# A change to a kernel

A Trainium2 kernel in Tile. Each change is traced through the code before it is run; then its result is given, and at the end why.

## The kernel

This version passes the check below.

~~~python
from contextlib import ExitStack
import concourse.bass as bass
import concourse.tile as tile
from concourse import mybir
from concourse.bass import ts
from concourse.masks import make_identity
from concourse._compat import with_exitstack
F32 = mybir.dt.float32
F32R = mybir.dt.float32r
AF = mybir.ActivationFunctionType
ALU = mybir.AluOpType
AX = mybir.AxisListType
PSUM = bass.MemoryType.PSUM
P = 128
LN_EPS = 1e-5
Q_EPS = 1e-6
CLAMP_LO = 1e-8
CLAMP_HI = 1.0 - 1e-8
@with_exitstack
def kernel_body(
    ctx: ExitStack,
    tc: tile.TileContext,
    x: bass.AP,
    gru_wT: bass.AP,
    gru_b: bass.AP,
    fus_wT: bass.AP,
    fus_b: bass.AP,
    gamma: bass.AP,
    beta: bass.AP,
    fc_wT: bass.AP,
    ffn_ln_w: bass.AP,
    ffn_ln_b: bass.AP,
    proj_wT: bass.AP,
    out: bass.AP,
):
    nc = tc.nc
    B, S, H = x.shape
    L = gru_wT.shape[0]
    F = fc_wT.shape[1]
    NC_ = H // P
    NT = S // P
    NF = F // P
    NQ = F // 512
    NP_ = NF // NC_
    TOK = 12
    const = ctx.enter_context(tc.tile_pool(name="const", bufs=1))
    small = ctx.enter_context(tc.tile_pool(name="small", bufs=8))
    wpool = ctx.enter_context(tc.tile_pool(name="wts", bufs=1))
    hp = ctx.enter_context(tc.tile_pool(name="h", bufs=6))
    dram = ctx.enter_context(tc.tile_pool(name="x1", bufs=1, space=bass.MemoryType.DRAM))
    rec = ExitStack()
    ctx.push(rec)
    fusp = rec.enter_context(tc.tile_pool(name="fus", bufs=1))
    tokp = rec.enter_context(tc.tile_pool(name="tok", bufs=TOK))
    xsp = rec.enter_context(tc.tile_pool(name="xs", bufs=9))
    stgp = rec.enter_context(tc.tile_pool(name="stg", bufs=4))
    x1 = [[dram.tile([P, H], F32, tag=f"x1_{b}_{t}", name=f"x1_{b}_{t}") for t in range(NT)] for b in range(B)]
    gw = [wpool.tile([P, NC_, H], F32, tag=f"w{l}", name=f"gw{l}") for l in range(L)]
    xs = {}
    def load_x(use, b, t, queue):
        xs[use, b, t] = xsp.tile([P, H], F32, tag="xs", name=f"x{use}_{b}_{t}")
        queue.dma_start(out=xs[use, b, t], in_=x[b, ts(t, P), :])
    def load_gw(l, queue):
        queue.dma_start(out=gw[l], in_=gru_wT[l].rearrange("(c p) h -> p c h", p=P))
    gb = const.tile([P, L, NC_], F32, name="gb")
    gam = const.tile([P, NC_], F32, name="gam")
    bet = const.tile([P, NC_], F32, name="bet")
    fb = const.tile([P, H], F32, name="fb")
    lnw = const.tile([P, NF], F32, name="lnw")
    lnb = const.tile([P, NF], F32, name="lnb")
    warm = const.tile([P, 1], F32, name="warm")
    nc.vector.memset(warm, 0.0)
    for t in range(0, NT, 2):
        load_x("n", 0, t, nc.sync)
        load_x("n", 0, t + 1, nc.scalar)
    load_gw(0, nc.scalar)
    nc.sync.dma_start(out=gb, in_=gru_b)
    for t in range(NT):
        load_x("n", 1, t, nc.sync)
    nc.sync.dma_start(out=gam, in_=gamma)
    nc.sync.dma_start(out=bet, in_=beta)
    fw = fusp.tile([P, 2 * NC_, H], F32, name="fw")
    nc.sync.dma_start(out=fb, in_=fus_b.broadcast_to([P, H]))
    nc.sync.dma_start(out=fw, in_=fus_wT.rearrange("(c p) h -> p c h", p=P))
    for l in range(1, L):
        load_gw(l, nc.sync)
    nc.sync.dma_start(out=lnw, in_=ffn_ln_w)
    nc.sync.dma_start(out=lnb, in_=ffn_ln_b)
    ident = const.tile([P, P], F32, name="ident")
    make_identity(nc, ident)
    ones = const.tile([P, P], F32, name="ones")
    nc.vector.memset(ones, 1.0)
    mhalf = const.tile([P, 1], F32, name="mhalf")
    nc.vector.memset(mhalf, -0.5)
    ngb = const.tile([P, L, NC_], F32, name="ngb")
    def stats(parts, name, rs=None):
        st = small.tile([P, NQ, 6], F32, tag="st", name=f"st_{name}")
        for i, p in enumerate(parts):
            nc.vector.bn_stats(st[:, i, :], p)
        mv = small.tile([P, 2], F32, tag="mv", name=f"mv_{name}")
        nc.vector.bn_aggr(mv, st[:, : len(parts), :].rearrange("p n s -> p (n s)"))
        ve = small.tile([P, 1], F32, tag="ve", name=f"ve_{name}")
        nc.vector.tensor_scalar(ve, mv[:, 1:2], LN_EPS, None, ALU.add)
        if rs is None:
            rs = small.tile([P, 1], F32, tag="rs", name=f"rs_{name}")
        nc.gpsimd.tensor_tensor(rs, ve, mhalf, ALU.pow)
        return mv[:, 0:1], rs
    def normalise(dst, src, mu_rs):
        nc.vector.tensor_scalar(dst, src, mu_rs[0], mu_rs[1], ALU.subtract, ALU.mult)
    def ternary(dst, w, hi_lo):
        nc.vector.tensor_scalar(dst, w, hi_lo[1], None, ALU.is_lt)
        nc.vector.scalar_tensor_tensor(dst, w, hi_lo[0], dst.bitcast(F32), ALU.is_gt, ALU.subtract)
    def fc_part(i):
        return fc_wT[ts(i % NC_, P), ts(i // NC_, 512)]
    def proj_part(i):
        return proj_wT[ts(i, P), :]
    NW = NQ * NC_
    fcq, pwq = [], []
    with rec, tc.manual_schedule():
        zp = rec.enter_context(tc.tile_pool(name="z", bufs=18))
        gp = rec.enter_context(tc.tile_pool(name="gate", bufs=3))
        ps_u = rec.enter_context(tc.tile_pool(name="ps_u", bufs=3, space=PSUM))
        ps_t = rec.enter_context(tc.tile_pool(name="ps_t", bufs=3, space=PSUM))
        ps_f = rec.enter_context(tc.tile_pool(name="ps_f", bufs=2, space=PSUM))
        nc.scalar.activation(warm, warm, AF.Sigmoid)
        now = [0]
        state = {}
        xT = {}
        rsv = {}
        turns, backs = [], []
        held = [0]
        class Tokens(list):
            def append(self, tile_):
                super().append(tile_)
                self.at = now[0] + 1
        def ready(at):
            if isinstance(at, Tokens):
                return len(at) == NT and at.at <= now[0]
            return at <= now[0] and held[0] < TOK
        def shares(cap_t, cap_b):
            mid, last = [], []
            for q, cap in ((turns, cap_t), (backs, cap_b)):
                for _ in range(cap):
                    if not q or not ready(q[0][0]):
                        break
                    take(q, mid, last)
            return mid, last
        left = {}
        def queue(q, key, at, go):
            left[key] = left.get(key, 0) + 1
            q.append((at, key, go))
        def take(q, mid, last):
            _, key, go = q.pop(0)
            left[key] -= 1
            m, e = go()
            if m is not None:
                mid.append(m)
            last.append(e)
        def need(*keys):
            while any(left.get(k) for k in keys):
                slot(None, 2, 2)
        def tokens(source, tok, rs, name):
            def go():
                src = source()
                mu, r = stats([src], name, rs)
                if tok is None:
                    return None, lambda: None
                nmr = small.tile([P, 1], F32, tag="nmr", name=f"nmr_{name}")
                held[0] += 1
                def mid():
                    nc.vector.scalar_tensor_tensor(nmr, mu, -1.0, r, ALU.mult, ALU.mult)
                def last():
                    tile_ = tokp.tile([P, H], F32, tag="tok", name=f"tok_{name}")
                    nc.scalar.activation(tile_, src, AF.Identity, bias=nmr, scale=r)
                    tok.append(tile_)
                return mid, last
            return go
        def turned(zs, t, name):
            def source():
                pt = ps_t.tile([P, H], F32, tag="pt", name=f"pt_{name}")
                for c in range(NC_):
                    nc.tensor.transpose(pt[:, ts(c, P)], zs[c][:, ts(t, P)], ident)
                return pt
            return source
        def back(toks, dst, c, affine, name):
            def go():
                pf = ps_f.tile([P, S], F32, tag="pf", name=f"pf_{name}")
                for t in range(NT):
                    nc.tensor.transpose(pf[:, ts(t, P)], toks[t][:, ts(c, P)], ident)
                if c == NC_ - 1:
                    held[0] -= NT
                def last():
                    if affine:
                        nc.scalar.activation(
                            dst()[:, c, :], pf, AF.Identity,
                            bias=bet[:, c : c + 1], scale=gam[:, c : c + 1],
                        )
                    else:
                        nc.scalar.copy(dst()[:, c, :], pf)
                return None, last
            return go
        def norm(s, zs, tag):
            toks, at = Tokens(), now[0]
            def dst():
                if s not in state:
                    state[s] = hp.tile([P, NC_, S], F32, tag="h", name=f"h_{s[0]}{s[1]}")
                return state[s]
            for t in range(NT):
                queue(turns, s, at + 2, tokens(turned(zs, t, f"{tag}_{t}"), toks, None, f"{tag}_{t}"))
            for c in range(NC_):
                queue(backs, s, toks, back(toks, dst, c, True, f"{tag}_{c}"))
        def norm_last(s, tag):
            rsv[s] = small.tile([P, NT], F32, tag="rsv", name=f"rsv_{tag}")
            zs = [state[s][:, c, :] for c in range(NC_)]
            for t in range(NT):
                queue(turns, s, now[0] + 2, tokens(turned(zs, t, f"{tag}_{t}"), None, rsv[s][:, t : t + 1], f"{tag}_{t}"))
        def norm_x(b, at, gap):
            toks = Tokens()
            def dst():
                if b not in xT:
                    xT[b] = hp.tile([P, NC_, S], F32, tag="h", name=f"xT_{b}")
                return xT[b]
            for t in range(NT):
                queue(xturns, b, at + gap * t, tokens(lambda t=t: xs["n", b, t], toks, None, f"x{b}_{t}"))
            for c in range(NC_):
                queue(xbacks, b, toks, back(toks, dst, c, False, f"x{b}_{c}"))
        xturns, xbacks = [], []
        def x_shares():
            mid, last = [], []
            for q in (xturns, xbacks):
                if q and ready(q[0][0]):
                    take(q, mid, last)
            return mid, last
        pace = [2]
        extra = []
        def slot(work=None, cap_t=1, cap_b=1):
            end = work() if work is not None else None
            mid, last = shares(cap_t, cap_b)
            m, e = x_shares()
            if end is not None:
                end(mid + m)
            else:
                for f in mid + m:
                    f()
            for f in last + e:
                f()
            if extra and now[0] % pace[0] == 0:
                extra.pop(0)()
            now[0] += 1
        def gates(h, l, o, name, scans):
            def work():
                u = ps_u.tile([P, S], F32, tag="u", name=f"u_{name}")
                for c in range(NC_):
                    nc.tensor.matmul(
                        u, lhsT=gw[l][:, c, ts(o, P)], rhs=h[:, c, :],
                        start=(c == 0), stop=(c == NC_ - 1),
                    )
                z = zp.tile([P, S], F32, tag="z", name=f"z_{name}")
                t = gp.tile([P, S], F32, tag="t", name=f"t_{name}")
                a = gp.tile([P, S], F32, tag="a", name=f"a_{name}")
                nc.scalar.activation(a, u, AF.Sigmoid, bias=ngb[:, l, o : o + 1], scale=-1.0)
                nc.scalar.activation(z, u, AF.Sigmoid, bias=gb[:, l, o : o + 1])
                nc.scalar.activation(t, u, AF.Tanh, bias=gb[:, l, o : o + 1])
                def end(mid):
                    nc.vector.tensor_scalar(a, a, CLAMP_HI, CLAMP_LO, ALU.min, ALU.max)
                    nc.vector.tensor_tensor(z, z, t, ALU.mult)
                    for f in mid:
                        f()
                    scans(a, z)
                return end
            return work
        def scan(dst, a, z, backward):
            d = slice(None, None, -1) if backward else slice(None)
            nc.vector.tensor_tensor_scan(dst[:, d], a[:, d], z[:, d], 0.0, ALU.mult, ALU.add)
        def first_layer(b, cap=1):
            need(b)
            zf, zb = [], []
            h = xT[b]
            for o in range(NC_):
                def scans(a, z, o=o):
                    f = zp.tile([P, S], F32, tag="z", name=f"zf_{b}_{o}")
                    scan(f, a, z, False)
                    scan(z, a, z, True)
                    zf.append(f)
                    zb.append(z)
                slot(gates(h, 0, o, f"{b}_0_{o}", scans), cap, cap)
            state[b, 0] = xT.pop(b)
            now[0] -= 1
            norm((b, 0), zf, f"{b}0_0")
            norm((b, 1), zb, f"{b}1_0")
            now[0] += 1
        def layer(s, l, cap=1):
            need(s)
            zs = []
            h = state[s]
            for o in range(NC_):
                def scans(a, z, o=o):
                    scan(z, a, z, s[1] == 1)
                    zs.append(z)
                    if l < L - 1:
                        nc.vector.tensor_tensor(z, z, h[:, o, :], ALU.add)
                    elif o == NC_ - 1:
                        for c in range(NC_):
                            nc.vector.tensor_tensor(h[:, c, :], zs[c], h[:, c, :], ALU.add)
                slot(gates(h, l, o, f"{s[0]}{s[1]}_{l}_{o}", scans), cap, cap)
            now[0] -= 1
            if l < L - 1:
                norm(s, zs, f"{s[0]}{s[1]}_{l}")
            else:
                norm_last(s, f"{s[0]}{s[1]}_{l}")
            now[0] += 1
        def fusion(b):
            need((b, 0), (b, 1))
            hs = [state.pop((b, 0)), state.pop((b, 1))]
            rs = [rsv.pop((b, 0)), rsv.pop((b, 1))]
            for t in range(NT):
                def work(t=t):
                    xt = xs["f", b, t]
                    nc.vector.tensor_tensor(xt, xt, fb, ALU.add)
                    pus = []
                    for d in range(2):
                        pu = ps_u.tile([P, H], F32, tag="u", name=f"pu_{b}_{t}_{d}")
                        for c in range(NC_):
                            nc.tensor.matmul(
                                pu, lhsT=hs[d][:, c, ts(t, P)], rhs=fw[:, d * NC_ + c, :],
                                start=(c == 0), stop=(c == NC_ - 1),
                            )
                        pus.append(pu)
                    def end(mid):
                        for f in mid:
                            f()
                        for d in range(2):
                            nc.vector.scalar_tensor_tensor(
                                xt, pus[d], rs[d][:, t : t + 1], xt, ALU.mult, ALU.add
                            )
                        nc.sync.dma_start(out=x1[b][t], in_=xt)
                    return end
                slot(work, 2, 2)
        sums = {n: const.tile([P, NW], F32, name=f"sums_{n}") for n in ("fc", "pw")}
        limits = {}
        def staged(part, i, name):
            w = stgp.tile([P, 512], F32, tag="stg", name=f"{name}_{i}")
            nc.sync.dma_start(out=w, in_=part(i))
            return w
        def absolute(part, i, name):
            w = staged(part, i, f"{name}a")
            nc.scalar.activation(w, w, AF.Abs, accum_out=sums[name][:, i : i + 1])
        def total(name):
            tot = const.tile([P, 1], F32, name=f"tot_{name}")
            nc.vector.tensor_reduce(tot, sums[name], AX.X, ALU.add)
            return tot
        def threshold(name, tot):
            pth = ps_u.tile([P, 512], F32, tag="u", name=f"pth_{name}")
            nc.tensor.matmul(pth[:, 0:1], lhsT=ones, rhs=tot, start=True, stop=True)
            absmean = const.tile([P, 1], F32, name=f"absmean_{name}")
            nc.vector.tensor_scalar(absmean, pth[:, 0:1], 1.0 / (H * F), Q_EPS, ALU.mult, ALU.add)
            hi = const.tile([P, 1], F32, name=f"hi_{name}")
            nc.vector.tensor_scalar(hi, absmean, 0.5, None, ALU.mult)
            lo = const.tile([P, 1], F32, name=f"lo_{name}")
            nc.vector.tensor_scalar(lo, absmean, -0.5, None, ALU.mult)
            limits[name] = (hi, lo)
        def quantised(made, part, i, name, new):
            if i % NC_ == 0:
                made.append(new(i // NC_))
            w = staged(part, i, f"{name}b")
            ternary(made[-1][:, i % NC_, :], w, limits[name])
        def new_fc(i):
            return wpool.tile([P, NC_, 512], F32R, tag=f"w{i}", name=f"fcq{i}")
        def new_pw(i):
            return hp.tile([P, NP_, 512], F32R, tag="h", name=f"pwq{i}")
        def fold_beta():
            pb = ps_u.tile([P, H], F32, tag="u", name="pb")
            for k in range(2 * NC_):
                c = k % NC_
                nc.tensor.matmul(
                    pb, lhsT=bet[:, c : c + 1].broadcast_to([P, P]), rhs=fw[:, k, :],
                    start=(k == 0), stop=(k == 2 * NC_ - 1),
                )
            def end(mid):
                for f in mid:
                    f()
                nc.vector.tensor_tensor(fb, pb, fb, ALU.add)
                for k in range(2 * NC_):
                    c = k % NC_
                    nc.vector.tensor_scalar(fw[:, k, :], fw[:, k, :], gam[:, c : c + 1], None, ALU.mult)
            return end
        def fold_mean(d):
            pm = ps_u.tile([P, H], F32, tag="u", name=f"pm_{d}")
            for c in range(NC_):
                nc.tensor.matmul(
                    pm, lhsT=ones, rhs=fw[:, d * NC_ + c, :], start=(c == 0), stop=(c == NC_ - 1),
                )
            def end(mid):
                for f in mid:
                    f()
                for c in range(NC_):
                    w = fw[:, d * NC_ + c, :]
                    nc.vector.scalar_tensor_tensor(w, pm, -1.0 / H, w, ALU.mult, ALU.add)
            return end
        def load_pair(use, b):
            for t in range(NT):
                load_x(use, b, t, nc.sync)
        def freed(l):
            for i in range(l * NC_, (l + 1) * NC_):
                extra.append(lambda i=i: quantised(fcq, fc_part, i, "fc", new_fc))
            if l < 2:
                for i in range(l * NC_, (l + 1) * NC_):
                    extra.append(lambda i=i: quantised(pwq, proj_part, i, "pw", new_pw))
        def start_x(b):
            srcs = [xs["n", b, t] for t in range(NT)]
            found = [stats([s], f"x{b}_{t}") for t, s in enumerate(srcs)]
            toks = Tokens()
            for t in range(NT):
                tile_ = tokp.tile([P, H], F32, tag="tok", name=f"tok_x{b}_{t}")
                if t == NT - 1:
                    normalise(tile_, srcs[t], found[t])
                else:
                    nmr = small.tile([P, 1], F32, tag="nmr", name=f"nmr_x{b}_{t}")
                    nc.vector.scalar_tensor_tensor(nmr, found[t][0], -1.0, found[t][1], ALU.mult, ALU.mult)
                    nc.scalar.activation(tile_, srcs[t], AF.Identity, bias=nmr, scale=found[t][1])
                toks.append(tile_)
            held[0] += NT
            xT[b] = hp.tile([P, NC_, S], F32, tag="h", name=f"xT_{b}")
            return [back(toks, lambda: xT[b], c, False, f"x{b}_{c}") for c in range(NC_)]
        for go in start_x(0):
            go()[1]()
        for go in start_x(1):
            queue(xbacks, 1, 0, go)
        nc.vector.tensor_scalar(ngb, gb, -1.0, None, ALU.mult)
        first_layer(0)
        first_layer(1, 2)
        slot(fold_beta, 2, 2)
        for b in range(0, B, 2):
            last_pair = b + 2 == B
            if b == 0:
                for name, part in (("fc", fc_part), ("pw", proj_part)):
                    for i in range(NW):
                        extra.append(lambda n=name, p=part, i=i: absolute(p, i, n))
                    tots = []
                    extra.append(lambda n=name, tots=tots: tots.append(total(n)))
                    extra.append(lambda n=name, tots=tots: threshold(n, tots[0]))
            for l in range(1, L):
                if last_pair:
                    pace[0] = 1
                    freed(l - 1)
                for s in ((b, 0), (b, 1), (b + 1, 0), (b + 1, 1)):
                    if l == L - 1 and not last_pair and s[1] == 0:
                        norm_x(s[0] + 2, now[0], 1)
                    if l == L - 2 and not last_pair and s[1] == 1:
                        load_pair("n", s[0] + 2)
                    layer(s, l, 2 if s[0] == 0 and l == 1 else 1)
                    if s[0] == 1 and l == 1:
                        slot(lambda d=s[1]: fold_mean(d))
            if last_pair:
                freed(L - 1)
            load_pair("f", b)
            if not last_pair:
                first_layer(b + 2)
            load_pair("f", b + 1)
            fusion(b)
            if not last_pair:
                first_layer(b + 3)
            fusion(b + 1)
        while extra:
            extra.pop(0)()
        for i in range(2 * NC_, NW):
            quantised(pwq, proj_part, i, "pw", new_pw)
    xpool = ctx.enter_context(tc.tile_pool(name="xres", bufs=3))
    pwp = ctx.enter_context(tc.tile_pool(name="rows", bufs=1))
    xres = {}
    tokp = ctx.enter_context(tc.tile_pool(name="ytok", bufs=4))
    ypool = ctx.enter_context(tc.tile_pool(name="y", bufs=2))
    gpool = ctx.enter_context(tc.tile_pool(name="g", bufs=2))
    accp = ctx.enter_context(tc.tile_pool(name="acc", bufs=1))
    ps_h = ctx.enter_context(tc.tile_pool(name="ps_h", bufs=2, space=PSUM))
    ps_x = ctx.enter_context(tc.tile_pool(name="ps_x", bufs=2, space=PSUM))
    ps_o = ctx.enter_context(tc.tile_pool(name="ps_o", bufs=1, space=PSUM))
    parts = []
    for v, name in ((lnw, "lnw"), (lnb, "lnb")):
        hi = const.tile([P, NF], F32R, name=f"{name}_hi")
        lo = const.tile([P, NF], F32R, name=f"{name}_lo")
        nc.vector.tensor_copy(hi, v)
        nc.vector.tensor_tensor(lo, v, hi.bitcast(F32), ALU.subtract)
        parts.append((hi, lo))
    def block_in(b):
        xres[b] = xpool.tile([P, NT, H], F32, tag="x1", name=f"xr{b}")
        for t in range(NT):
            nc.sync.dma_start(out=xres[b][:, t, :], in_=x1[b][t])
        srcs = [xres[b][:, t, :] for t in range(NT)]
        found = [stats([s], f"y{b}_{t}") for t, s in enumerate(srcs)]
        toks = []
        for t in range(NT):
            tok = tokp.tile([P, H], F32, tag="tok", name=f"ytok_{b}_{t}")
            normalise(tok, srcs[t], found[t])
            toks.append(tok)
        hi = ypool.tile([P, NC_, S], F32R, tag="yhi", name=f"yhi_{b}")
        lo = ypool.tile([P, NC_, S], F32R, tag="ylo", name=f"ylo_{b}")
        for c in range(NC_):
            px = ps_x.tile([P, S], F32, tag="px", name=f"py_{b}_{c}")
            for t in range(NT):
                nc.tensor.transpose(px[:, ts(t, P)], toks[t][:, ts(c, P)], ident)
            nc.scalar.copy(hi[:, c, :], px)
            nc.vector.tensor_tensor(lo[:, c, :], px, hi.bitcast(F32)[:, c, :], ALU.subtract)
        return hi, lo
    ys = {0: block_in(0), 1: block_in(1)}
    rows = []
    for (hi, lo), name in zip(parts, ("c1", "c2")):
        pc = ps_x.tile([P, H], F32, tag="px", name=f"p_{name}")
        for k in range(NF):
            for i, part in enumerate((hi, lo)):
                nc.tensor.matmul(
                    pc, lhsT=part[:, k : k + 1].broadcast_to([P, P]), rhs=pwq[k // NP_][:, k % NP_, :],
                    start=(k == 0 and i == 0), stop=(k == NF - 1 and i == 1),
                )
        row = pwp.tile([P, H], F32, tag=name, name=name)
        nc.scalar.copy(row, pc)
        rows.append(row)
    c1, c2 = rows
    def ffn(b):
        yhi, ylo = ys.pop(b)
        for t in range(NT):
            xt = xres[b][:, t, :]
            nc.gpsimd.tensor_tensor(xt, xt, c2, ALU.add)
        po = [ps_o.tile([P, H], F32, tag=f"po{t}", name=f"po_{b}_{t}") for t in range(NT)]
        acc = accp.tile([P, S], F32, tag="acc", name=f"acc_{b}")
        acc2 = accp.tile([P, S], F32, tag="acc2", name=f"acc2_{b}")
        def fc(k):
            ph = ps_h.tile([P, S], F32, tag="ph", name=f"ph_{b}_{k}")
            for c in range(NC_):
                w = fcq[k // NP_][:, c, ts(k % NP_, P)]
                nc.tensor.matmul(ph, lhsT=w, rhs=yhi[:, c, :], start=(c == 0), stop=False)
                nc.tensor.matmul(ph, lhsT=w, rhs=ylo[:, c, :], start=False, stop=(c == NC_ - 1))
            g = gpool.tile([P, S], F32, tag="g", name=f"g_{b}_{k}")
            nc.scalar.activation(g, ph, AF.Gelu)
            ghi = gpool.tile([P, S], F32R, tag="ghi", name=f"ghi_{b}_{k}")
            nc.scalar.activation(ghi, g, AF.Copy, scale=lnw[:, k : k + 1])
            sq = gpool.tile([P, S], F32, tag="sq", name=f"sq_{b}_{k}")
            nc.scalar.activation(sq, g, AF.Square)
            glo = gpool.tile([P, S], F32R, tag="glo", name=f"glo_{b}_{k}")
            nc.vector.scalar_tensor_tensor(
                glo, g, lnw[:, k : k + 1], ghi.bitcast(F32), ALU.mult, ALU.subtract
            )
            return g, sq, ghi, glo
        prev = None
        for k in range(NF + 1):
            cur = fc(k) if k < NF else None
            if prev is not None:
                g, sq, ghi, glo = prev
                kp = k - 1
                for t in range(NT):
                    for i, part in enumerate((ghi, glo)):
                        nc.tensor.matmul(
                            po[t], lhsT=part[:, ts(t, P)], rhs=pwq[kp // NP_][:, kp % NP_, :],
                            start=(kp == 0 and i == 0), stop=(kp == NF - 1 and i == 1),
                        )
                if kp == 0:
                    first = (g, sq)
                elif kp == 1:
                    nc.vector.tensor_tensor(acc, first[0], g, ALU.add)
                    nc.vector.tensor_tensor(acc2, first[1], sq, ALU.add)
                else:
                    nc.vector.tensor_tensor(acc, acc, g, ALU.add)
                    nc.vector.tensor_tensor(acc2, acc2, sq, ALU.add)
            prev = cur
        pst = ps_x.tile([P, 512], F32, tag="px", name=f"pst_{b}")
        for t in range(NT):
            for i, v in enumerate((acc, acc2)):
                nc.tensor.matmul(
                    pst[:, 2 * t + i : 2 * t + i + 1], lhsT=v[:, ts(t, P)], rhs=ones[:, 0:1],
                    start=True, stop=True,
                )
        sums = small.tile([P, NT, 2], F32, tag="sums", name=f"sums_{b}")
        nc.vector.tensor_scalar(
            sums, pst[:, 0 : 2 * NT].rearrange("p (t i) -> p t i", i=2), 1.0 / F, None, ALU.mult
        )
        nmu = small.tile([P, NT], F32, tag="nmu", name=f"nmu_{b}")
        nc.vector.tensor_scalar(nmu, sums[:, :, 0], -1.0, None, ALU.mult)
        var = small.tile([P, NT], F32, tag="var", name=f"var_{b}")
        nc.vector.tensor_tensor(var, nmu, sums[:, :, 0], ALU.mult)
        nc.vector.tensor_tensor(var, var, sums[:, :, 1], ALU.add)
        nc.vector.tensor_scalar(var, var, 0.0, LN_EPS, ALU.max, ALU.add)
        rsg = small.tile([P, NT], F32, tag="rsg", name=f"rsg_{b}")
        nc.gpsimd.tensor_tensor(rsg, var, mhalf.broadcast_to([P, NT]), ALU.pow)
        for t in range(NT):
            xt = xres[b][:, t, :]
            cen = gpool.tile([P, H], F32, tag="sq", name=f"cen_{b}_{t}")
            nc.vector.scalar_tensor_tensor(cen, c1, nmu[:, t : t + 1], po[t], ALU.mult, ALU.add)
            nc.vector.scalar_tensor_tensor(xt, cen, rsg[:, t : t + 1], xt, ALU.mult, ALU.add)
            nc.sync.dma_start(out=out[b, ts(t, P), :], in_=xt)
    for b in range(B):
        ffn(b)
        if b + 2 < B:
            ys[b + 2] = block_in(b + 2)
def kernel(**inputs):
    import numpy as _np
    import concourse.bacc as _bacc
    import concourse.tile as _tile
    from concourse.bass_utils import run_bass_kernel_spmd as _run
    L = 4
    def cols(v):
        return v.reshape(-1, P).T
    x = _np.asarray(inputs["x"])
    cond = _np.asarray(inputs["cond_1024"])[:L]
    laid = {
        "x": x,
        "gru_wT": _np.asarray(inputs["ctx_1024"])[:L].transpose(0, 2, 1),
        "gru_b": cond.reshape(L, -1, P).transpose(2, 0, 1),
        "fus_wT": _np.asarray(inputs["L0_xcond_fusion_W"]).T,
        "fus_b": _np.asarray(inputs["L0_xcond_fusion_b"]).reshape(1, -1),
        "gamma": cols(_np.asarray(inputs["L0_xcond_ln_gamma"])),
        "beta": cols(_np.asarray(inputs["L0_xcond_ln_beta"])),
        "fc_wT": _np.asarray(inputs["L0_ffn_W_fc"]).T,
        "ffn_ln_w": cols(_np.asarray(inputs["L0_ffn_ln_w"])),
        "ffn_ln_b": cols(_np.asarray(inputs["L0_ffn_ln_b"])),
        "proj_wT": _np.asarray(inputs["L0_ffn_W_proj"]).T,
    }
    nc = _bacc.Bacc("TRN2", target_bir_lowering=False, num_devices=1)
    arrays, args = {}, []
    for name, a in laid.items():
        a = _np.ascontiguousarray(a)
        arrays[f"in_{name}_dram"] = a
        args.append(
            nc.dram_tensor(f"in_{name}_dram", a.shape, mybir.dt.from_np(a.dtype), kind="ExternalInput").ap()
        )
    args.append(nc.dram_tensor("out_0_dram", x.shape, F32, kind="ExternalOutput").ap())
    with _tile.TileContext(nc) as tc:
        kernel_body(tc, *args)
    r = _run(nc, [arrays], core_ids=[0])
    return r.results[0]["out_0_dram"]
~~~

## The check

Each version is built for the chip and then run in the instruction-level simulator with its race detector on. The run must end, and the outputs must be finite and agree with the reference within bounds. A version can fail by a data race, a semaphore race, a deadlock, NaN or inf, wrong values, a read of memory that it has not written, or a refusal by the build. The simulator fills memory that was never written with NaN and refuses most reads of bytes that still belong to an earlier tile. Tile gives a tile its slot at its first write; tiles of one tag take their slots in the order in which the code first writes them, while other ready work may be reordered; a deadlock over slots is found when the kernel is built. The race detector takes semaphore waits and drains, with what follows from them, as order. Queue order serves between TensorE's matmuls and transposes, except in the row-tile case below; on another engine it does not order a compute instruction's write after an earlier compute instruction's read, whatever the distance. It also counts as data races, when nothing orders them, two engines on one PSUM bank and 32-partition quadrant, reads included; two matmuls from different row tiles of one tiling mode into one bank and quadrant; and two Pool instructions in which different Q7 cores both read or both write the same 16 partitions, the cores being counted from each operand's start partition. A wait on an engine's compute instruction covers its earlier compute instructions. Most reads of SBUF or PSUM bytes last written under another tensor's name are refused, padding included.

## Change 1, to the kernel above

~~~diff
--- before.py
+++ after.py
@@ -48,11 +48,13 @@
     wpool = ctx.enter_context(tc.tile_pool(name="wts", bufs=1))
     hp = ctx.enter_context(tc.tile_pool(name="h", bufs=6))
     dram = ctx.enter_context(tc.tile_pool(name="x1", bufs=1, space=bass.MemoryType.DRAM))
+    tokp = ctx.enter_context(tc.tile_pool(name="tok", bufs=TOK))
+    xsp = ctx.enter_context(tc.tile_pool(name="xs", bufs=9))
+    zp = ctx.enter_context(tc.tile_pool(name="z", bufs=16))
+    ps_f = ctx.enter_context(tc.tile_pool(name="ps_f", bufs=2, space=PSUM))
     rec = ExitStack()
     ctx.push(rec)
     fusp = rec.enter_context(tc.tile_pool(name="fus", bufs=1))
-    tokp = rec.enter_context(tc.tile_pool(name="tok", bufs=TOK))
-    xsp = rec.enter_context(tc.tile_pool(name="xs", bufs=9))
     stgp = rec.enter_context(tc.tile_pool(name="stg", bufs=4))
     x1 = [[dram.tile([P, H], F32, tag=f"x1_{b}_{t}", name=f"x1_{b}_{t}") for t in range(NT)] for b in range(B)]
     gw = [wpool.tile([P, NC_, H], F32, tag=f"w{l}", name=f"gw{l}") for l in range(L)]
@@ -114,14 +116,28 @@
         return fc_wT[ts(i % NC_, P), ts(i // NC_, 512)]
     def proj_part(i):
         return proj_wT[ts(i, P), :]
+    def load_y(b):
+        for t in range(NT):
+            xs["y", b, t] = xsp.tile([P, H], F32, tag="xs", name=f"xy_{b}_{t}")
+            nc.sync.dma_start(out=xs["y", b, t], in_=x1[b][t])
+    ys = {}
+    def y_chunk(b, toks, c, px):
+        for t in range(NT):
+            nc.tensor.transpose(px[:, ts(t, P)], toks[t][:, ts(c, P)], ident)
+        def split():
+            hi = zp.tile([P, S], F32R, tag="z", name=f"yhi_{b}_{c}")
+            lo = zp.tile([P, S], F32R, tag="z", name=f"ylo_{b}_{c}")
+            nc.scalar.copy(hi, px)
+            nc.vector.tensor_tensor(lo, px, hi.bitcast(F32), ALU.subtract)
+            ys.setdefault(b, []).append((hi, lo))
+        return split
     NW = NQ * NC_
     fcq, pwq = [], []
-    with rec, tc.manual_schedule():
-        zp = rec.enter_context(tc.tile_pool(name="z", bufs=18))
+    ctx.enter_context(tc.manual_schedule())
+    with rec:
         gp = rec.enter_context(tc.tile_pool(name="gate", bufs=3))
         ps_u = rec.enter_context(tc.tile_pool(name="ps_u", bufs=3, space=PSUM))
         ps_t = rec.enter_context(tc.tile_pool(name="ps_t", bufs=3, space=PSUM))
-        ps_f = rec.enter_context(tc.tile_pool(name="ps_f", bufs=2, space=PSUM))
         nc.scalar.activation(warm, warm, AF.Sigmoid)
         now = [0]
         state = {}
@@ -224,6 +240,20 @@
                 queue(xturns, b, at + gap * t, tokens(lambda t=t: xs["n", b, t], toks, None, f"x{b}_{t}"))
             for c in range(NC_):
                 queue(xbacks, b, toks, back(toks, dst, c, False, f"x{b}_{c}"))
+        def norm_y(b):
+            toks = Tokens()
+            def turn_back(c):
+                def go():
+                    pf = ps_f.tile([P, S], F32, tag="pf", name=f"py_{b}_{c}")
+                    last = y_chunk(b, toks, c, pf)
+                    if c == NC_ - 1:
+                        held[0] -= NT
+                    return None, last
+                return go
+            for t in range(NT):
+                queue(xturns, ("y", b), 0, tokens(lambda t=t: xs["y", b, t], toks, None, f"y{b}_{t}"))
+            for c in range(NC_):
+                queue(xbacks, ("y", b), toks, turn_back(c))
         xturns, xbacks = [], []
         def x_shares():
             mid, last = [], []
@@ -448,6 +478,10 @@
                         norm_x(s[0] + 2, now[0], 1)
                     if l == L - 2 and not last_pair and s[1] == 1:
                         load_pair("n", s[0] + 2)
+                    if last_pair and s == (b, 1) and l == L - 2:
+                        load_y(0)
+                    if last_pair and s == (b, 0) and l == L - 1:
+                        norm_y(0)
                     layer(s, l, 2 if s[0] == 0 and l == 1 else 1)
                     if s[0] == 1 and l == 1:
                         slot(lambda d=s[1]: fold_mean(d))
@@ -456,141 +490,164 @@
             load_pair("f", b)
             if not last_pair:
                 first_layer(b + 2)
-            load_pair("f", b + 1)
-            fusion(b)
-            if not last_pair:
+            if last_pair:
+                fusion(b)
+                load_pair("f", b + 1)
+            else:
+                load_pair("f", b + 1)
+                fusion(b)
                 first_layer(b + 3)
+            if last_pair:
+                for i in range(2 * NC_, 3 * NC_):
+                    extra.append(lambda i=i: quantised(pwq, proj_part, i, "pw", new_pw))
             fusion(b + 1)
         while extra:
             extra.pop(0)()
-        for i in range(2 * NC_, NW):
+        for i in range(3 * NC_, NW):
             quantised(pwq, proj_part, i, "pw", new_pw)
-    xpool = ctx.enter_context(tc.tile_pool(name="xres", bufs=3))
-    pwp = ctx.enter_context(tc.tile_pool(name="rows", bufs=1))
-    xres = {}
-    tokp = ctx.enter_context(tc.tile_pool(name="ytok", bufs=4))
-    ypool = ctx.enter_context(tc.tile_pool(name="y", bufs=2))
-    gpool = ctx.enter_context(tc.tile_pool(name="g", bufs=2))
-    accp = ctx.enter_context(tc.tile_pool(name="acc", bufs=1))
-    ps_h = ctx.enter_context(tc.tile_pool(name="ps_h", bufs=2, space=PSUM))
-    ps_x = ctx.enter_context(tc.tile_pool(name="ps_x", bufs=2, space=PSUM))
-    ps_o = ctx.enter_context(tc.tile_pool(name="ps_o", bufs=1, space=PSUM))
-    parts = []
-    for v, name in ((lnw, "lnw"), (lnb, "lnb")):
-        hi = const.tile([P, NF], F32R, name=f"{name}_hi")
-        lo = const.tile([P, NF], F32R, name=f"{name}_lo")
-        nc.vector.tensor_copy(hi, v)
-        nc.vector.tensor_tensor(lo, v, hi.bitcast(F32), ALU.subtract)
-        parts.append((hi, lo))
-    def block_in(b):
-        xres[b] = xpool.tile([P, NT, H], F32, tag="x1", name=f"xr{b}")
+    gpool = ctx.enter_context(tc.tile_pool(name="g", bufs=3, reuse_waits="tile"))
+    partp = ctx.enter_context(tc.tile_pool(name="parts", bufs=4, reuse_waits="tile"))
+    accp = ctx.enter_context(tc.tile_pool(name="acc", bufs=1, reuse_waits="tile"))
+    ps_x = ctx.enter_context(tc.tile_pool(name="ps_x", bufs=2, space=PSUM, reuse_waits="tile"))
+    ps_o = ctx.enter_context(tc.tile_pool(name="ps_o", bufs=1, space=PSUM, reuse_waits="tile"))
+    LAG = 2
+    comb = hp.tile([P, NF, 4, 32], F32R, tag="h", name="comb")
+    for i, v in enumerate((lnw, lnb)):
+        v = v.unsqueeze(2).broadcast_to([P, NF, 32])
+        nc.vector.tensor_copy(comb[:, :, 2 * i, :], v)
+        nc.vector.tensor_tensor(comb[:, :, 2 * i + 1, :], v, comb[:, :, 2 * i, :].bitcast(F32), ALU.subtract)
+    pick = []
+    for i in range(2):
+        s = const.tile([P, P], F32, name=f"pick{i}")
+        nc.vector.memset(s, 0.0)
+        for j in range(2):
+            r = 64 * i + 32 * j
+            nc.vector.memset(s[r : r + 1, :], 1.0)
+        pick.append(s)
+    rows = {}
+    def row_piece(i):
+        if i < NC_:
+            if i == 0:
+                rows["p"] = ps_x.tile([P, H], F32, tag="px", name="prow")
+            for k in range(i * NP_, (i + 1) * NP_):
+                nc.tensor.matmul(
+                    rows["p"], lhsT=comb[:, k, :, :].rearrange("p i r -> p (i r)"),
+                    rhs=pwq[k // NP_][:, k % NP_, :], start=(k == 0), stop=(k == NF - 1),
+                )
+        elif i == NC_:
+            rows["s"] = tokp.tile([P, H], F32, tag="tok", name="srow")
+            nc.scalar.copy(rows["s"], rows["p"])
+        else:
+            j = i - NC_ - 1
+            pr = ps_x.tile([P, H], F32, tag="px", name=f"prow{j}")
+            nc.tensor.matmul(pr, lhsT=pick[j], rhs=rows["s"], start=True, stop=True)
+            rows[j] = accp.tile([P, H], F32, tag=f"row{j}", name=f"row{j}")
+            nc.scalar.copy(rows[j], pr)
+    acc, po, first, stat = {}, {}, {}, {}
+    def fc(b, k):
+        ph = ps_f.tile([P, S], F32, tag="pf", name=f"ph_{b}_{k}")
+        for c in range(NC_):
+            w = fcq[k // NP_][:, c, ts(k % NP_, P)]
+            for i in range(2):
+                nc.tensor.matmul(
+                    ph, lhsT=w, rhs=ys[b][c][i], start=(c == 0 and i == 0), stop=(c == NC_ - 1 and i == 1),
+                )
+        g = gpool.tile([P, S], F32, tag="g", name=f"g_{b}_{k}")
+        nc.scalar.activation(g, ph, AF.Gelu)
+        sq = gpool.tile([P, S], F32, tag="sq", name=f"sq_{b}_{k}")
+        nc.scalar.activation(sq, g, AF.Square)
+        ghi = partp.tile([P, S], F32R, tag="ghi", name=f"ghi_{b}_{k}")
+        nc.scalar.activation(ghi, g, AF.Copy, scale=lnw[:, k : k + 1])
+        if k == 0:
+            first[b] = (g, sq)
+        else:
+            if k == 1:
+                acc[b] = [accp.tile([P, S], F32, tag=f"acc{i}", name=f"acc{i}_{b}") for i in range(2)]
+            for i, v in enumerate((g, sq)):
+                nc.vector.tensor_tensor(acc[b][i], first[b][i] if k == 1 else acc[b][i], v, ALU.add)
+        glo = partp.tile([P, S], F32R, tag="glo", name=f"glo_{b}_{k}")
+        nc.vector.scalar_tensor_tensor(
+            glo, g, lnw[:, k : k + 1], ghi.bitcast(F32), ALU.mult, ALU.subtract
+        )
+        return ghi, glo
+    def proj(b, k, *parts):
+        if k == 0:
+            po[b] = [ps_o.tile([P, H], F32, tag=f"po{t}", name=f"po_{b}_{t}") for t in range(NT)]
         for t in range(NT):
-            nc.sync.dma_start(out=xres[b][:, t, :], in_=x1[b][t])
-        srcs = [xres[b][:, t, :] for t in range(NT)]
-        found = [stats([s], f"y{b}_{t}") for t, s in enumerate(srcs)]
-        toks = []
-        for t in range(NT):
-            tok = tokp.tile([P, H], F32, tag="tok", name=f"ytok_{b}_{t}")
-            normalise(tok, srcs[t], found[t])
-            toks.append(tok)
-        hi = ypool.tile([P, NC_, S], F32R, tag="yhi", name=f"yhi_{b}")
-        lo = ypool.tile([P, NC_, S], F32R, tag="ylo", name=f"ylo_{b}")
-        for c in range(NC_):
-            px = ps_x.tile([P, S], F32, tag="px", name=f"py_{b}_{c}")
-            for t in range(NT):
-                nc.tensor.transpose(px[:, ts(t, P)], toks[t][:, ts(c, P)], ident)
-            nc.scalar.copy(hi[:, c, :], px)
-            nc.vector.tensor_tensor(lo[:, c, :], px, hi.bitcast(F32)[:, c, :], ALU.subtract)
-        return hi, lo
-    ys = {0: block_in(0), 1: block_in(1)}
-    rows = []
-    for (hi, lo), name in zip(parts, ("c1", "c2")):
-        pc = ps_x.tile([P, H], F32, tag="px", name=f"p_{name}")
-        for k in range(NF):
-            for i, part in enumerate((hi, lo)):
+            for i, part in enumerate(parts):
                 nc.tensor.matmul(
-                    pc, lhsT=part[:, k : k + 1].broadcast_to([P, P]), rhs=pwq[k // NP_][:, k % NP_, :],
+                    po[b][t], lhsT=part[:, ts(t, P)], rhs=pwq[k // NP_][:, k % NP_, :],
                     start=(k == 0 and i == 0), stop=(k == NF - 1 and i == 1),
                 )
-        row = pwp.tile([P, H], F32, tag=name, name=name)
-        nc.scalar.copy(row, pc)
-        rows.append(row)
-    c1, c2 = rows
-    def ffn(b):
-        yhi, ylo = ys.pop(b)
+    def token_stats(b):
+        su = small.tile([P, 2, NT], F32, tag="su", name=f"su_{b}")
+        for i, v in enumerate(acc.pop(b)):
+            pst = ps_x.tile([P, 512], F32, tag="px", name=f"pst_{b}_{i}")
+            for t in range(NT):
+                nc.tensor.transpose(pst[:, ts(t, P)], v[:, ts(t, P)], ident)
+            nc.vector.tensor_reduce(su[:, i, :], pst.rearrange("p (t f) -> p t f", t=NT), AX.X, ALU.add)
+        nc.vector.tensor_scalar(su, su, 1.0 / F, None, ALU.mult)
+        var = small.tile([P, NT], F32, tag="var", name=f"var_{b}")
+        nc.vector.tensor_tensor(var, su[:, 0, :], su[:, 0, :], ALU.mult)
+        nc.vector.tensor_tensor(var, su[:, 1, :], var, ALU.subtract)
+        nc.vector.tensor_scalar(var, var, 0.0, LN_EPS, ALU.max, ALU.add)
+        rs = small.tile([P, NT], F32, tag="rsg", name=f"rsg_{b}")
+        nc.gpsimd.tensor_tensor(rs, var, mhalf.broadcast_to([P, NT]), ALU.pow)
+        def last():
+            nmr = small.tile([P, NT], F32, tag="nmrg", name=f"nmrg_{b}")
+            nc.vector.scalar_tensor_tensor(nmr, su[:, 0, :], -1.0, rs, ALU.mult, ALU.mult)
+            for t in range(NT):
+                xt = xs["y", b, t]
+                nc.vector.scalar_tensor_tensor(xt, rows[0], nmr[:, t : t + 1], xt, ALU.mult, ALU.add)
+        stat[b] = rs
+        return last
+    def finish(b):
         for t in range(NT):
-            xt = xres[b][:, t, :]
-            nc.gpsimd.tensor_tensor(xt, xt, c2, ALU.add)
-        po = [ps_o.tile([P, H], F32, tag=f"po{t}", name=f"po_{b}_{t}") for t in range(NT)]
-        acc = accp.tile([P, S], F32, tag="acc", name=f"acc_{b}")
-        acc2 = accp.tile([P, S], F32, tag="acc2", name=f"acc2_{b}")
-        def fc(k):
-            ph = ps_h.tile([P, S], F32, tag="ph", name=f"ph_{b}_{k}")
-            for c in range(NC_):
-                w = fcq[k // NP_][:, c, ts(k % NP_, P)]
-                nc.tensor.matmul(ph, lhsT=w, rhs=yhi[:, c, :], start=(c == 0), stop=False)
-                nc.tensor.matmul(ph, lhsT=w, rhs=ylo[:, c, :], start=False, stop=(c == NC_ - 1))
-            g = gpool.tile([P, S], F32, tag="g", name=f"g_{b}_{k}")
-            nc.scalar.activation(g, ph, AF.Gelu)
-            ghi = gpool.tile([P, S], F32R, tag="ghi", name=f"ghi_{b}_{k}")
-            nc.scalar.activation(ghi, g, AF.Copy, scale=lnw[:, k : k + 1])
-            sq = gpool.tile([P, S], F32, tag="sq", name=f"sq_{b}_{k}")
-            nc.scalar.activation(sq, g, AF.Square)
-            glo = gpool.tile([P, S], F32R, tag="glo", name=f"glo_{b}_{k}")
-            nc.vector.scalar_tensor_tensor(
-                glo, g, lnw[:, k : k + 1], ghi.bitcast(F32), ALU.mult, ALU.subtract
-            )
-            return g, sq, ghi, glo
-        prev = None
-        for k in range(NF + 1):
-            cur = fc(k) if k < NF else None
-            if prev is not None:
-                g, sq, ghi, glo = prev
-                kp = k - 1
-                for t in range(NT):
-                    for i, part in enumerate((ghi, glo)):
-                        nc.tensor.matmul(
-                            po[t], lhsT=part[:, ts(t, P)], rhs=pwq[kp // NP_][:, kp % NP_, :],
-                            start=(kp == 0 and i == 0), stop=(kp == NF - 1 and i == 1),
-                        )
-                if kp == 0:
-                    first = (g, sq)
-                elif kp == 1:
-                    nc.vector.tensor_tensor(acc, first[0], g, ALU.add)
-                    nc.vector.tensor_tensor(acc2, first[1], sq, ALU.add)
-                else:
-                    nc.vector.tensor_tensor(acc, acc, g, ALU.add)
-                    nc.vector.tensor_tensor(acc2, acc2, sq, ALU.add)
-            prev = cur
-        pst = ps_x.tile([P, 512], F32, tag="px", name=f"pst_{b}")
-        for t in range(NT):
-            for i, v in enumerate((acc, acc2)):
-                nc.tensor.matmul(
-                    pst[:, 2 * t + i : 2 * t + i + 1], lhsT=v[:, ts(t, P)], rhs=ones[:, 0:1],
-                    start=True, stop=True,
-                )
-        sums = small.tile([P, NT, 2], F32, tag="sums", name=f"sums_{b}")
-        nc.vector.tensor_scalar(
-            sums, pst[:, 0 : 2 * NT].rearrange("p (t i) -> p t i", i=2), 1.0 / F, None, ALU.mult
-        )
-        nmu = small.tile([P, NT], F32, tag="nmu", name=f"nmu_{b}")
-        nc.vector.tensor_scalar(nmu, sums[:, :, 0], -1.0, None, ALU.mult)
-        var = small.tile([P, NT], F32, tag="var", name=f"var_{b}")
-        nc.vector.tensor_tensor(var, nmu, sums[:, :, 0], ALU.mult)
-        nc.vector.tensor_tensor(var, var, sums[:, :, 1], ALU.add)
-        nc.vector.tensor_scalar(var, var, 0.0, LN_EPS, ALU.max, ALU.add)
-        rsg = small.tile([P, NT], F32, tag="rsg", name=f"rsg_{b}")
-        nc.gpsimd.tensor_tensor(rsg, var, mhalf.broadcast_to([P, NT]), ALU.pow)
-        for t in range(NT):
-            xt = xres[b][:, t, :]
-            cen = gpool.tile([P, H], F32, tag="sq", name=f"cen_{b}_{t}")
-            nc.vector.scalar_tensor_tensor(cen, c1, nmu[:, t : t + 1], po[t], ALU.mult, ALU.add)
-            nc.vector.scalar_tensor_tensor(xt, cen, rsg[:, t : t + 1], xt, ALU.mult, ALU.add)
+            xt = xs["y", b, t]
+            nc.vector.scalar_tensor_tensor(xt, po[b][t], stat[b][:, t : t + 1], xt, ALU.mult, ALU.add)
             nc.sync.dma_start(out=out[b, ts(t, P), :], in_=xt)
-    for b in range(B):
-        ffn(b)
-        if b + 2 < B:
-            ys[b + 2] = block_in(b + 2)
+    found, ytok = {}, {}
+    def y_stats(b, t):
+        if t < NT:
+            mu, rs = stats([xs["y", b, t]], f"y{b}_{t}")
+            found[t] = (mu, rs)
+        if t > 0:
+            mu, rs = found.pop(t - 1)
+            nmr = small.tile([P, 1], F32, tag="nmr", name=f"nmr_y{b}_{t}")
+            nc.vector.scalar_tensor_tensor(nmr, mu, -1.0, rs, ALU.mult, ALU.mult)
+            tok = tokp.tile([P, H], F32, tag="tok", name=f"ytok_{b}_{t}")
+            nc.scalar.activation(tok, xs["y", b, t - 1], AF.Identity, bias=nmr, scale=rs)
+            ytok.setdefault(b, []).append(tok)
+    waiting = []
+    for j in range(B * NF + LAG):
+        b, k = divmod(j, NF)
+        late = []
+        if b < B:
+            waiting.append((b, k, *fc(b, k)))
+        if k == 0 and b > 0:
+            late.append(token_stats(b - 1))
+        if b == 0 and 2 <= k < 2 + NC_ + 3:
+            row_piece(k - 2)
+        if b + 1 < B and k >= NF - NC_:
+            px = ps_x.tile([P, S], F32, tag="px", name=f"py_{b + 1}_{k}")
+            late.append(y_chunk(b + 1, ytok[b + 1], k - (NF - NC_), px))
+        if j >= LAG:
+            done = waiting.pop(0)
+            proj(*done)
+        for f in late:
+            f()
+        if j >= LAG and done[1] == NF - 1:
+            finish(done[0])
+        if b < B:
+            at = 10 if b == 0 else 3
+            if at <= k < at + NT:
+                xt = xs["y", b, k - at]
+                nc.vector.tensor_tensor(xt, xt, rows[1], ALU.add)
+            if b + 1 < B:
+                if k == 5:
+                    load_y(b + 1)
+                if 7 <= k <= 7 + NT:
+                    y_stats(b + 1, k - 7)
 def kernel(**inputs):
     import numpy as _np
     import concourse.bacc as _bacc
~~~

### Trace

1. The hunks, in order.
 - Pools `tok` (12), `xs` (9), `z` (now 16, was 18) and `ps_f` (2) move out of `rec` into `ctx`, so they live to the end.
 - `load_y` adds xs tiles under key "y"; `y_chunk` adds transposes and hi/lo pairs in tag "z".
 - `manual_schedule` now covers the whole rest of the kernel.
 - `norm_y` queues four tokens and four backs on `xturns`/`xbacks`.
 - The last pair gets `load_y(0)`, `norm_y(0)`, a later `load_pair("f", b+1)`, and four pw extras before `fusion(b+1)`.
 - The FFN is rewritten: pools g (3), parts (4), acc (1), ps_x (2), ps_o (1); `comb` in tag "h", `pick`, `row_piece`, lagged `proj`, `token_stats`, `finish`, `y_stats`.

2. Shapes. `setup_inputs` is not printed. The code fits H = S = 512, F = 2048: NC_ = NT = NQ = NP_ = 4, NF = 16, NW = 16. L = 4 is printed. B is even; the pair logic and `load_y(0)` in the last pair fit B = 4, which is used below.

3. PSUM banks. In the recurrence: ps_f 2 + ps_u 3 + ps_t 3 = 8. In the FFN: ps_f 2 + ps_x 2 + ps_o with four tags = 8. Eight is exactly what the chip has.

4. SBUF. Recurrence, KiB: wts 32, h 48, tok 24, xs 18, z 32, fus 16, stg 8, gate 12 = 190. In the FFN, fus, stg and gate (36) go; g 12, parts 16 and acc 8 come, also 36. Const and small add some 8 KiB, giving about 198 of 208. The recurrence shrank by 4 KiB against the passing version, less 1 KiB for `pick`.

5. Does z fit in 16 during the recurrence? `first_layer(0)` leaves 8 tiles, last slot 3. `first_layer(1, 2)` runs slots 4 to 7: 10 after slot 4, 12 after slot 5. In slot 6 `work()` takes the 13th, then `shares` emits t2 and t3 of the first zf set, which frees four before the f tile. A middle layer holds its 4, the previous 4 and one more, since turns run in slots n+2 to n+5: 9. So 16 is enough there.

6. And with y0's eight tiles? `norm_y(0)` is called before layer (2,0) at l = 3. Its tokens run in slots n+1 to n+4, one per slot; `self.at` becomes n+5; its backs run n+5 to n+8, two z each. At n+5 the older layer's four are still held when the new z is written: 5, then their last transposes come before the split's first write. Later layers at l = 3 use `norm_last`, which reads `state`, so their four z end at the adds of o = 3. The peak is about 8 + 4. All four backs end within the 16 slots of l = 3, so `ys[0]` has four pairs.

7. Could `held` block these? Turns stop at 12, but a complete set's backs need only `len(at) == NT and at.at <= now[0]`, and the last back subtracts 4. At most two sets can be partial, so a full set always drains.

8. xs, nine slots. `load_y(0)` comes at l = 2, when the n and f tiles of earlier blocks are consumed. f2 makes 8. `fusion(2)` then stores and releases f2 before f3 is asked for: one spare, then three freed. The sync queue has the x1 stores ahead of those loads, so no cycle. With slots drawn from a free set, y0 staying put does not matter. The new order of `fusion(b)` and `load_pair` is what avoids 12 live tiles.

9. h, six slots. In the last pair four states plus pwq0 and pwq1 fill it. pwq2 is written in slots of `fusion(3)`, after `fusion(2)` has emitted the last reads of its two states; pwq3 takes the other; `comb` takes one that `fusion(3)` frees. Extras keep i in order: 8 to 11, then `range(3 * NC_, NW)` gives 12 to 15, so `made[-1]` is right. fcq3's four items fall in `fusion(2)`'s four slots, after gw3's last matmul.

10. FFN loop, first trips. j = 0: fc(0,0), `first[0]`. j = 1: acc tiles get first + v. j = 2: fc(0,2), row_piece(0), proj(0,0). ghi/glo live at that moment: k 0, 1, 2, so 3 of 4. g and sq: the k = 0 tiles are last read at k = 1, with 3 slots. ph alternates over two pf slots, each read only by Gelu.

11. Rows. `row_piece` runs at k 2 to 8: four matmul pieces (start at k index 0, stop at 15), a copy at 6, then the two picks at 7 and 8. comb's 128 columns are lnw_hi, lnw_lo, lnb_hi, lnb_lo in 32s; pick0 has ones in rows 0 and 32, pick1 in 64 and 96. So rows[0] is the lnw projection and rows[1] the lnb one. rows[1] is first read at k = 10, rows[0] at j = 16. prow is one full-array group in its own bank, nothing else opened there.

12. Middle trips. k = 5: load_y(1), 8 xs tiles. k = 7 to 11: y_stats, the tokens for t 0 to 3 written at k 8 to 11. k = 12 to 15: y_chunk(1, ytok, 0..3), z 8 + 8 = 16, exactly full; the layer z are all released. For ys[2] at j = 28 to 31, ys[0]'s readers ended at j = 15. ps_x: prow, two picks, py by turns, then the two pst at j = 16 after the last py's split; each has its readers emitted first.

13. Block change. j = 16: fc(1,0), token_stats(0) with acc complete from fc(0,15), proj(0,14), then `last` adds rows[0]·nmr. j = 17: fc(1,1) writes acc of block 1 after token_stats popped and read acc of block 0; proj(0,15); finish(0). j = 18: proj(1,0) rewrites po after finish's reads. load_y(2) at j = 21 finds y0's tiles stored. End: j = 64 does token_stats(3) and proj(3,14), j = 65 proj(3,15) and finish(3).

14. Values. The transposed acc has tokens on partitions; the reduction over 128 gives sums per token. var = E[g²] − mean², clamped. The output is x1 + c2 − mu·rs·c1 + rs·po, as before. The tokens of block b+1 read xs before rows[1] is added, which happens in block b+1 at k = 3 or later; block 0's were read in the recurrence, and the add comes at k = 10.

15. Operand legality. Pool touches only SBUF (`var`, `mhalf`). The VectorE operations have one PSUM tensor each: px, pst, po. memset rows start at 0, 32, 64, 96. The fp32r operands are all written as F32R. The Trainium skill's PSUM page makes ScalarE and VectorE on one bank a collision; split's VectorE read follows the ScalarE copy through `hi`.

16. Open point: `reuse_waits="tile"` and closing `rec` under `manual_schedule` rest on the builder, whose lines are not printed. If its waits are per tile, g, parts and acc wait for the old fus, stg and gate tiles, and ps_x/ps_o for ps_u/ps_t. Nothing printed shows a missing one.

17. Forecast: a pass. The riskiest access is z at exactly 16 when ys[1] is written beside ys[0]; it closes because fc(0,·) only needs ys[0] and no layer z remains. The residual risk is a slot deadlock or a race at the reuse of the closed pools.

Verdict before the run: it passes the check (chance of passing: 75 in 100).

### Result

The version passed the check. It also gave the right result on a Trainium2 chip.

## Why change 1 passed

A near version deadlocked:

~~~text
DeadlockException: Deadlock detected!
Tile xf_7_1_10075 (needed by I-10076, InstDMACopy from kernel.py::64) is waiting for a slot of tag 'xs' of pool 'xs' (bufs=9); all of that tag's slots are held by xf_6_0_10065, xf_6_1_10067, xf_6_2_10069, xf_6_3_10071, xf_7_0_10073, xy_0_0_8968, xy_0_1_8970, xy_0_2_8972, xy_0_3_8974.
Tile pu_6_2_1_10160 (needed by I-10161, InstMatmult from kernel.py::354) is waiting for a slot of tag 'u' of pool 'ps_u' (bufs=3); all of that tag's slots are held by pu_6_1_0_10113, pu_6_1_1_10118, pu_6_2_0_10155.
If the tiles on a line above must be live at the same time, raise bufs= for their tag or give some of them another tag.
[cut]
~~~

From that version to this one:

~~~diff
--- before.py
+++ after.py
@@ -491,7 +491,10 @@
             if not last_pair:
                 first_layer(b + 2)
-            load_pair("f", b + 1)
-            fusion(b)
-            if not last_pair:
+            if last_pair:
+                fusion(b)
+                load_pair("f", b + 1)
+            else:
+                load_pair("f", b + 1)
+                fusion(b)
                 first_layer(b + 3)
             if last_pair:
~~~

The most fragile place is tag "xs" with `bufs=9`. From `load_y(0)` on, four xy_0 tiles stay there until block 0's output. The last pair's first f load makes eight tiles, leaving one slot.

The version calls `fusion(b)` before `load_pair("f", b + 1)`. Fusion's `nc.sync.dma_start(out=x1[b][t], in_=xt)`, the last reader of each xf_6 tile, therefore precedes the xf_7 loads on the sync queue. Four slots come free, and the second load needs three of them.

The near version loaded first, asking for 4 + 4 + 4 = 12 tiles. The message shows xf_7_1 waiting while four xf_6, four xy_0 and xf_7_0 hold all nine slots. The xf_6 stores stand behind that load.

The second line, pu_6_2_1 waiting on `ps_u`, likely follows: the staged load of a `quantised` extra is also behind xf_7_1, and its `ternary` stops VectorE before it reads pu_6_1.

Earlier pairs keep the old order safely because no y tiles exist yet. The deciding rule, a slot wait on an in-order queue ahead of the release, comes from the code and the message. The near version was stopped while building, so it gave no program for a chip.

The trace in hindsight. The forecast was right. Step 8 decided it: it counted 8 of 9, named the store-before-load order and the 12 tiles avoided.

False: step 2, "B = 4, which is used below". The message's xf_6 and xf_7 make the last pair 6 and 7, so B = 8. Hence step 13's "j = 64 does token_stats(3)" and "j = 65" should be j = 128, with `token_stats(7)`, and j = 129. The last-pair block names in steps 6, 8 and 9 shift likewise; their counts stand.

Step 16 rested on unprinted builder behaviour, and step 17 kept a doubt over slots and reuse of the closed pools. The passing build settles the slots; the race-checked run covers that reuse in the simulator. Step 17 ranked z at 16 above xs as the riskiest access.

To carry over. When a change keeps tiles of a shared tag live across a later phase, count the tag's live tiles there, and check that each slot-releasing DMA is issued before the load on the same queue that needs the slot.
